# A change to a kernel

A Trainium2 kernel in raw Bass. Each change is traced through the code before it is run; then its result is given, and at the end why.

## The inputs

From the reference program:

~~~python
kernel_name = 'mk_gnn_preln_d2_gnn_r8_8e4a7e'
_drawn_inputs = setup_inputs
def setup_inputs(seed: int=0):
    np.random.seed(seed)
    _w = jnp.asarray
    def _rec_inputs():
        import jax
        import jax.numpy as jnp
        _gk = jax.random.key(seed)
        x = -0.0002117 + 1 * jax.random.normal(jax.random.fold_in(_gk, 1), (3125, 1024), jnp.float32)
        src = jax.random.randint(jax.random.fold_in(_gk, 2), (50000,), 0, 3125, jnp.int32)
        dst = jax.random.randint(jax.random.fold_in(_gk, 3), (50000,), 0, 3125, jnp.int32)
        _o = jnp.argsort(dst, stable=True)
        src = src[_o]
        dst = dst[_o]
        return (x, src, dst)
    x, src, dst = _rec_inputs()
    def _L0_gnn_setup():
        import jax, jax.numpy as jnp
        import numpy as np
        N = 3125
        E = 50000
        H = 4
        C = 256
        D_IN = 1024
        NEG_SLOPE = 0.2
        key = jax.random.key(seed)
        k1, k2, k3, k4, k5, k6 = jax.random.split(key, 6)
        x = jax.random.normal(k1, (N, D_IN), dtype=jnp.float32)
        edge_index = jax.random.randint(k2, (2, E), 0, N, dtype=jnp.int64)
        scale = 1.0 / np.sqrt(D_IN)
        W = jax.random.normal(k3, (D_IN, H * C), dtype=jnp.float32) * scale
        att_src = jax.random.normal(k4, (H, C), dtype=jnp.float32) * 0.1
        att_dst = jax.random.normal(k5, (H, C), dtype=jnp.float32) * 0.1
        bias = jax.random.normal(k6, (H * C,), dtype=jnp.float32) * 0.01
        return {'x': x, 'edge_index': edge_index, 'W': W, 'att_src': att_src, 'att_dst': att_dst, 'bias': bias}
    _L0_gnn_all = _L0_gnn_setup()
    _L0_gnn_in = {k: v for k, v in _L0_gnn_all.items() if k in ('W', 'att_src', 'att_dst', 'bias')}
    del _L0_gnn_all
    def _L1_gnn_setup():
        import jax, jax.numpy as jnp
        import numpy as np
        NEG_SLOPE = 0.1
        EPS = 1e-05
        key = jax.random.key(seed)
        k1, k2, k3, k4, k5 = jax.random.split(key, 5)
        N, E, DIN, DOUT = (1250, 20000, 1024, 1024)
        x = jax.random.normal(k1, (N, DIN), dtype=jnp.float32)
        W = jax.random.normal(k2, (DIN, DOUT), dtype=jnp.float32) * 0.02
        a = jax.random.normal(k3, (1, 2 * DOUT), dtype=jnp.float32) * 0.02
        src = jax.random.randint(k4, (E,), 0, N, dtype=jnp.int64)
        dst = jax.random.randint(k5, (E,), 0, N, dtype=jnp.int64)
        return {'x': x, 'W': W, 'a': a, 'src': src, 'dst': dst}
    _L1_gnn_all = _L1_gnn_setup()
    _L1_gnn_in = {k: v for k, v in _L1_gnn_all.items() if k in ('W', 'a')}
    del _L1_gnn_all
    return {'x': x, 'src': src, 'dst': dst, 'L0_gnn_W': _L0_gnn_in['W'], 'L0_gnn_att_src': _L0_gnn_in['att_src'], 'L0_gnn_att_dst': _L0_gnn_in['att_dst'], 'L0_gnn_bias': _L0_gnn_in['bias'], 'L1_gnn_W': _L1_gnn_in['W'], 'L1_gnn_a': _L1_gnn_in['a']}
def setup_inputs(seed=0):
    import zlib
    import numpy as np
    out = dict(_drawn_inputs(seed))
    spreads = {}
    factors = {'L0_gnn_bias': 7.729, 'L1_gnn_a': 4.539}
    for name, (base, spread) in spreads.items():
        noise = np.random.default_rng([zlib.crc32(name.encode()), seed]).standard_normal(out[name].shape)
        drawn = base * np.exp(spread * noise) if base else spread * noise
        out[name] = jnp.asarray(drawn.astype(out[name].dtype))
    for name, factor in factors.items():
        out[name] = (out[name] * factor).astype(out[name].dtype)
    return out
~~~

## The kernel

This version passes the check below. Parts that the changes do not touch are left out, as marked.

~~~python
from contextlib import ExitStack
import concourse.bass as bass
from concourse import mybir
F32 = mybir.dt.float32
F32R = mybir.dt.float32r
BF16 = mybir.dt.bfloat16
F16 = mybir.dt.float16
U32 = mybir.dt.uint32
I32 = mybir.dt.int32
ALU = mybir.AluOpType
ACT = mybir.ActivationFunctionType
AX_X = mybir.AxisListType.X
P = 128
N = 3125
D = 1024
H = 4
C = D // H
# ... lines 18 to 23 left out
TILES = -(-N // P)
NP = TILES * P
TAIL = N - (TILES - 1) * P
KC = D // P
HALF = 512
# ... lines 29 to 31 left out
GW = GT * P
# ... lines 33 to 39 left out
NWP = TILES * QW
RC = 5
OWN = RC - 1
# ... lines 43 to 51 left out
BLK = 392
EJ = 4
EQ = BLK // EJ
EPAD = BLK * P
CHUNKS = 28
CW = EPAD // CHUNKS
CB = BLK // CHUNKS
# ... lines 59 to 63 left out
RUN = P // RUNS
# ... lines 65 to 80 left out
    def then(ins, sem):
        seen[sem.name] = seen.get(sem.name, 0) + 1
        ins.then_inc(sem, 1)
        eng.wait_ge(sem, seen[sem.name])
    return then
def build(nc, x, src, dst, w0, att_src, att_dst, bias, w1, a1, out):
# ... lines 87 to 97 left out
    with ExitStack() as ctx:
        ident = ctx.enter_context(nc.sbuf_tensor("ident", [P, P], F32))
        flag = ctx.enter_context(nc.sbuf_tensor("flag", [1, 1], I32))
        with ExitStack() as sparse:
            def sb(name, shape, dt=F32):
                return sparse.enter_context(nc.sbuf_tensor(name, shape, dt))
# ... lines 104 to 131 left out
def lists_and_project(nc, x, src, dst, w0, att_src, att_dst, w1, a1, pack_d, last_d, win_d, va_d, list_d,
                      table0, ident, found, found_last, shift, idx0, idx0_last, idx0_first, idx0_last_first, loc0,
                      loc0_last, a_src, a_dst, iota, nid, near16):
    LEN = EJ * P
    AHEAD = 3
# ... lines 137 to 140 left out
    with ExitStack() as ctx:
        ctx.enter_context(nc.cleanup_on_exit())
        def sb(name, shape, dt=F32):
            return ctx.enter_context(nc.sbuf_tensor(name, shape, dt))
        def sem(name):
            return nc.alloc_semaphore("p_" + name)
        with ExitStack() as early:
# ... lines 148 to 155 left out
            sw_f = eb("sw_f", [EQ, LEN])
            pay_f = eb("pay_f", [EQ, LEN])
        w_low = sb("w0_low", [P, KC, D], F32R)
        w_high = sb("w0_high", [P, KC, D], F32R)
# ... lines 160 to 164 left out
        hT_high = [sb(f"hT_high{k}", [P, KC, P], F32R) for k in range(2)]
        hT_low = [sb("hT_low0", [P, KC, P], F32R)]
        with ExitStack() as early:
# ... lines 168 to 173 stand in the diff
        var = [sb(f"var_l0_{k}", [P, 1]) for k in range(2)]
        std = [sb(f"std_l0_{k}", [P, 1]) for k in range(2)]
        rstd = [sb(f"rstd_l0_{k}", [P, 1]) for k in range(2)]
        nbias = [sb(f"nbias_l0_{k}", [P, 1]) for k in range(2)]
        eps = sb("eps", [P, 1])
        tail_pack = sb("tail_pack", [TAIL_ROWS // 2, 2 * PULL], I32)
        last16 = sb("last16", [EQ, EJ, P // PULL], BF16)
        win16 = sb("win16", [EQ, LEN], BF16)
        chunk = [sb(f"chunk{k}", [NWP, CW], BF16) for k in range(AHEAD)]
        mine = [sb(f"mine{k}", [NWP, CW], F16) for k in range(2)]
        running = sb("running", [NWP, CW], F16)
        placed = [sb(f"placed{k}", [NWP, CW], F16) for k in range(2)]
        bases = sb("bases", [NWP, CHUNKS + 1])
        starts = sb("starts", [NWP, CHUNKS], U32)
        full = sb("full", [NWP, 1])
        sign = sb("sign", [P, 1])
        region0 = sb("region0", [P, 1])
# ... lines 191 to 198 left out
        ones16 = sb("ones16", [P, 1], F16)
        wid = sb("wid", [P, 1])
# ... lines 201 to 211 left out
        sw_T = sb("sw_T", [P, BLK], I32)
        pay_T = sb("pay_T", [P, BLK], I32)
        field_T = sb("field_T", [P, BLK], I32)
        win_T = sb("win_T", [P, BLK], F16)
# ... lines 216 to 231 left out
        nought = ctx.enter_context(nc.psum_tensor("nought", [P, HALF], F32))
        mm = ctx.enter_context(nc.psum_tensor("mm", [P, D], F32))
        small = ctx.enter_context(nc.psum_tensor("small", [P, HALF], F32))
        tp = [ctx.enter_context(nc.psum_tensor(f"tp{k}", [P, HALF], F32)) for k in range(2)]
        aux = [ctx.enter_context(nc.psum_tensor(f"aux{k}", [P, HALF], F32)) for k in range(2)]
        w_in = [sem(f"w_in{k}") for k in range(KC)]
        w_rounded = sem("w_rounded")
        w_split = sem("w_split")
# ... lines 240 to 245 left out
        va0_kept = sem("va0_kept")
# ... lines 247 to 255 left out
        h_used = sem("h_used")
        hT_done = sem("hT_done")
# ... lines 258 to 263 stand in the diff
        row_out = [sem(f"row_out{k}") for k in range(2)]
        pads_set = sem("pads_set")
# ... lines 266 to 278 left out
        parts_ready = sem("parts_ready")
        parts_turned = sem("parts_turned")
        parts_kept = sem("parts_kept")
# ... lines 282 to 291 left out
        chunk_in = [sem(f"chunk_in{k}") for k in range(AHEAD)]
        chunk_used = sem("chunk_used")
        scanned = sem("scanned")
        placed_done = sem("placed_done")
        ranked = sem("ranked")
# ... lines 297 to 310 left out
        near, inside, valid, idx_f = (lines[:, k * CAP:(k + 1) * CAP] for k in range(4))
        field = lines[:, 4 * CAP:5 * CAP].bitcast(I32)
# ... lines 313 to 319 stand in the diff
            own = next(g for g in (chunks_of(i) for i in range(-1, TILES)) if c in g)
            return own[0], own[-1] + 1
        def packed_at(c):
            n = c - group(c)[0]
            return aux[1][0:NWP, 2 * n * SPAN:2 * (n + 1) * SPAN]
        @block.sync
        def _(sp):
            def in_blocks(line, j, size=EQ):
                return line[j * EQ * P:(j * EQ + size) * P].rearrange("(q i) -> q i", i=P)
# ... lines 329 to 334 left out
            def load_chunk(c):
                if c == 0:
                    sp.wait_ge(win_out, 16 * EJ)
                if c >= AHEAD:
                    sp.wait_ge(chunk_used, c - AHEAD + 1)
                sp.dma_start(chunk[c % AHEAD][:, :], win_d[0:1, c * CW:(c + 1) * CW].to_broadcast([NWP, CW]))\
                    .then_inc(chunk_in[c % AHEAD], 16)
            load(0)
            sp.wait_ge(pads_set, 2)
            for e_sb, e_in in ((d_i, dst), (s_i, src)):
# ... lines 345 to 347 left out
                sp.dma_start(e_sb[0:whole, (EJ - 1) * P:LEN], in_blocks(e_in, EJ - 1, whole)).then_inc(edges_in, 16)
# ... lines 349 to 371 left out
            sp.wait_ge(last_out, 16 * EJ)
# ... lines 373 to 393 left out
        def _(pool):
            pool.memset(d_i[:, :], PAD_NODE).then_inc(pads_set, 1)
            pool.memset(s_i[:, :], PAD_NODE).then_inc(pads_set, 1)
            pool.memset(ident[:, :], 0.0).then_inc(ident_zero, 1)
# ... lines 398 to 417 left out
            def split_scores(i):
                k = i % 2
                parts16 = row[k][:, D + H:ROW0].bitcast(BF16).rearrange("p (h j) -> p h j", j=PARTS)
                pool.wait_ge(scores_kept, 2 * i + 2)
# ... lines 422 to 431 left out
            pool.wait_ge(pack_out, 16 * (EJ + 1))
            for j in range(1 + RUNS):
                cols = slice(OWN * P + (j - 1) * RUN, OWN * P + j * RUN) if j else slice(0, OWN * P)
# ... lines 435 to 446 left out
        def _(act):
# ... lines 448 to 468 left out
            def keep_transposed(i, k):
                act.wait_ge(h_used, 2 * i + k + 1)
                if i >= 2:
                    act.wait_ge(scored, i - 1)
                act.activation(hT_high[i % 2][:, k * half:(k + 1) * half, :].rearrange("p k n -> p (k n)"), tp[k][:, :],
                               ACT.Copy).then_inc(hT_done, 1)
            def keep_turned_w(c):
                for k in range(2):
# ... lines 477 to 479 left out
                    act.activation(wT[k][:, :], tp[k][:, :], ACT.Copy).then_inc(wT_kept, 1)
            def round_w(c):
                act.wait_ge(w_in[c], 16)
                if c == half:
                    act.wait_ge(last_done, 1)
                    act.wait_ge(pack_out, 16 * (EJ + 1))
                    act.wait_ge(win_done, 1)
                    act.wait_ge(parts_turned, 2)
                act.activation(w_high[:, c, :], w_sb[:, c, :], ACT.Copy).then_inc(w_rounded, 1)
            def keep_xp(i):
                k = i % 2
                act.wait_ge(mm_done, i + 1)
# ... lines 492 to 497 stand in the diff
                act.dma_start(rows(table0, i), row[i % 2][:, :]).then_inc(row_out[i % 2], 16)
# ... lines 499 to 501 left out
            keep_transposed(0, 0)
# ... lines 503 to 532 stand in the diff
                        .then_inc(list_kept, 1)
                    act.activation(loc0[:, :, :].rearrange("p c w -> p (c w)"), aux[1][:, 0:RC * NWP], ACT.Copy)\
                        .then_inc(list_kept, 1)
            act.wait_ge(va_turned, 1)
            act.activation(att_rows[:, :], aux[0][0:2 * KC, 0:P], ACT.Copy).then_inc(va_kept, 1)
# ... lines 538 to 541 left out
        def _(pe):
            def transpose_h(i, k):
# ... lines 544 to 549 left out
                for n in range(half):
                    c = k * half + n
                    last = pe.transpose(tp[k][:, n * P:(n + 1) * P], ht[i % 2][:, c * P:(c + 1) * P], ident[:, :])
                last.then_inc(h_used, 1)
            def multiply(i, part):
                k = i % 2
                pe.wait_ge(hT_done, 2 * i + part + 1)
# ... lines 557 to 585 stand in the diff
                          start=c == 0, stop=False, skip_group_check=True)
                last = pe.matmul(scores[:, 0:2 * H], hT_low[k][:, c, :], va0[:, c, 0, :], start=False, stop=c == KC - 1,
                                 skip_group_check=True)
                if c == KC - 1:
                    last.then_inc(scored, 1)
            def turn_w(c, k):
# ... lines 592 to 598 left out
                for n in range(half):
                    b = k * half + n
                    last = pe.transpose(tp[k][:, n * P:(n + 1) * P], w_sb[:, c, b * P:(b + 1) * P],
                                        ident[:, :])
                last.then_inc(wT_turned, 1)
            def apply_att(c, k):
                pe.wait_ge(wT_kept, 2 * c + k + 1)
                by_head = va_sums.rearrange("p (k j h) -> p k h j", k=KC, j=2)
                for n in range(half):
                    b = k * half + n
# ... lines 609 to 614 stand in the diff
                first, _ = group(c)
                if first >= 1:
                    pe.wait_ge(spread_done, first)
                for i in range(CB):
                    col = (c - first) * CB + i
                    last = pe.matmul(aux[0][:, col:col + 1], placed[c % 2][:, i * P:(i + 1) * P], ones16[0:NWP, :],
                                     start=True, stop=True)
                last.then_inc(ranked, 1)
            def pack_part(i, n):
                chunks = chunks_of(i - 3)
                count = len(chunks) * CB
# ... lines 626 to 637 left out
            def turn_lists(ranks, runs):
# ... lines 639 to 641 left out
                for n, (lists, shared) in enumerate(((idx_f, idx_f[:, OWN * P:CAP]), (near, from_back[:, :]))):
                    for c in range(RC):
                        last = pe.transpose(aux[n][:, c * NWP:(c + 1) * NWP],
                                            lists[:, c * P:(c + 1) * P] if c < OWN else shared, ident[0:NWP, 0:NWP])
                    last.then_inc(list_turned, 1)
                pe.wait_ge(list_kept, 2)
            pe.wait_ge(ident_set, 1)
            transpose_h(0, 0)
# ... lines 650 to 660 stand in the diff
            pe.wait_ge(att_kept, 1)
            for c in range(KC):
                for k in range(2):
# ... lines 664 to 675 stand in the diff
                for c in chunks_of(i - 1):
                    add_ranks(c)
# ... lines 678 to 681 left out
            pe.transpose(aux[0][0:2 * KC, 0:P], va[:, :], ident[:, :]).then_inc(va_turned, 1)
        @block.vector
        def _(dve):
# ... lines 685 to 694 left out
            def split_h(i, k):
                dve.wait_ge(hT_done, 2 * i + k + 1)
                part = slice(k * half, (k + 1) * half)
                dve.tensor_tensor(hT_low[i % 2][:, part, :].rearrange("p k n -> p (k n)"), tp[k][:, :],
                                  hT_high[i % 2][:, part, :].bitcast(F32).rearrange("p k n -> p (k n)"),
                                  ALU.subtract).then_inc(low_done, 1)
            def split_w(c):
                dve.wait_ge(w_rounded, c + 1)
                dve.wait_ge(wT_turned, 2 * c + 2)
                dve.tensor_tensor(w_low[:, c, :], w_sb[:, c, :], w_high[:, c, :].bitcast(F32),
                                  ALU.subtract).then_inc(w_split, 1)
            def split_va():
                dve.wait_ge(va0_kept, 1)
# ... lines 708 to 715 stand in the diff
            def split_edges():
                dve.wait_ge(edges_in, 160)
                then(dve.tensor_scalar(part_i[0][:, :], d_i[:, :], 5, None, ALU.logical_shift_right), part_done)
                dve.tensor_copy(last16[:, :, :].rearrange("q j r -> q (j r)"),
                                part_i[0][:, :].rearrange("q (r i) -> q r i", i=PULL)[:, :, PULL - 1])\
                    .then_inc(last_done, 1)
                then(dve.tensor_scalar(part_i[1][:, :], s_i[:, :], 5, None, ALU.logical_shift_right), part_done)
                dve.tensor_copy(win16[:, :], part_i[1][:, :]).then_inc(win_done, 1)
                dve.scalar_tensor_tensor(out=pack[:, :], in0=d_i[:, :], scalar=float(PAD_NODE + 1), in1=s_i[:, :],
                                         op0=ALU.mult, op1=ALU.add).then_inc(pack_done, 1)
                then(dve.tensor_scalar(part_i[2][:, :], s_i[:, :], PAIR - 1, None, ALU.bitwise_and), part_done)
                dve.tensor_copy(sw_f[:, :], part_i[1][:, :]).then_inc(parts_ready, 1)
                dve.scalar_tensor_tensor(out=pay_f[:, :], in0=d_i[:, :], scalar=2.0 * PAIR, in1=part_i[2][:, :],
                                         op0=ALU.mult, op1=ALU.add).then_inc(parts_ready, 1)
# ... lines 730 to 770 left out
            def fields():
                dve.wait_ge(parts_kept, 3)
                then(dve.tensor_scalar(field_T[:, :], pay_T[:, :], 10, None, ALU.logical_shift_right), field_math)
                then(dve.tensor_scalar(high_T[:, :], field_T[:, :], -1.0, float(FIELD - 1), ALU.mult, ALU.add),
                     field_math)
                then(dve.tensor_scalar(field_T[:, :], pay_T[:, :], FIELD - 1, None, ALU.bitwise_and), field_math)
                then(dve.tensor_scalar(low_T[:, :], field_T[:, :], -1.0, float(FIELD - 1), ALU.mult, ALU.add),
                     field_math)
                then(dve.tensor_scalar(field_T[:, :], sw_T[:, :], 1, None, ALU.bitwise_and), field_math)
                then(dve.tensor_scalar(way[:, :], field_T[:, :], -2.0, 1.0, ALU.mult, ALU.add), field_math)
                then(dve.tensor_scalar(way0[:, :], field_T[:, :], float(SPAN + 1), -1.0, ALU.mult, ALU.add),
                     field_math)
            def rank_chunk(c):
                dve.wait_ge(chunk_in[c % AHEAD], 16 * (c // AHEAD + 1))
                if c >= 2:
                    dve.wait_ge(placed_done, c - 1)
                then(dve.tensor_scalar(mine[c % 2][:, :], chunk[c % AHEAD][:, :], wid[0:NWP, :], None, ALU.is_equal),
                     chunk_used)
                if c >= 1:
                    dve.wait_ge(placed_done, c)
                then(dve.tensor_tensor_scan(running[:, :], mine[c % 2][:, :], nought[0:NWP, 0:1].to_broadcast([NWP, CW]),
                                            0.0, ALU.add, ALU.max), scanned)
                then(dve.scalar_tensor_tensor(out=bases[:, c + 1:c + 2], in0=running[:, CW - 1:CW],
                                              scalar=bases[:, c:c + 1], in1=full[:, :], op0=ALU.add, op1=ALU.min), scanned)
                then(dve.scalar_tensor_tensor(out=starts[:, c:c + 1], in0=bases[:, c:c + 1], scalar=sign[0:NWP, :],
                                              in1=region0[0:NWP, :], op0=ALU.mult, op1=ALU.add), scanned)
                if c >= 2:
                    dve.wait_ge(ranked, c - 1)
                dve.tensor_tensor(placed[c % 2][:, :], running[:, :], mine[c % 2][:, :], ALU.mult)\
                    .then_inc(placed_done, 1)
            def spread_chunk(c):
                k = c % 2
                first, end = group(c)
                cols = slice(c * CB, (c + 1) * CB)
                def along(line, n):
                    return line.rearrange("p (b o) -> p b o", o=1).to_broadcast([P, CB, n])
                def across(line, n):
                    return line.rearrange("p (a n) -> p a n", a=1).to_broadcast([P, CB, n])
# ... lines 809 to 812 left out
                dve.wait_ge(ranked, end)
# ... lines 814 to 854 left out
            then(dve.scalar_tensor_tensor(out=region0[:, :], in0=wid[:, :], scalar=float(REGION), in1=region0[:, :],
# ... lines 856 to 859 left out
            then(dve.tensor_copy(spots[:, :], iota[:, 0:SPAN]), consts)
            then(dve.tensor_scalar(shift[:, :], shift[:, :], float(WIN), None, ALU.mult), consts)
# ... lines 862 to 870 stand in the diff
            first_rows()
            for c in range(half, KC):
                split_w(c)
            split_va()
            fields()
# ... lines 876 to 894 stand in the diff
                if VA_STEP <= i and i - VA_STEP < KC:
                    score_w1(i - VA_STEP)
            keep_scores(TILES - 1)
            for c in chunks_of(TILES - 3):
                keep_run(c)
            merge_shared()
def attend(nc, x, bias, va_d, list_d, table0, table1, x1_d, al_d, ident,
# ... lines 902 to 905 left out
    with ExitStack() as ctx:
        ctx.enter_context(nc.cleanup_on_exit())
        def sb(name, shape, dt=F32):
            return ctx.enter_context(nc.sbuf_tensor(name, shape, dt))
        def sem(name):
            return nc.alloc_semaphore("a_" + name)
# ... lines 912 to 954 left out
        small = ctx.enter_context(nc.psum_tensor("small0", [P, HALF], F32))
# ... lines 956 to 999 left out
        scored = sem("scored1")
# ... lines 1001 to 1031 left out
        def _(sp):
            def load_rows(t):
                if t == TILES - 1:
                    sp.wait_ge(ring_free, RC * (TILES - 2) + 1)
                elif t >= 1:
                    sp.wait_ge(scored, 2 * t)
# ... lines 1038 to 1060 left out
            sp.dma_start(va_bc[:, :, :].rearrange("p j n -> p (j n)"),
                         flat(va_d).rearrange("(o n) -> o n", o=1).to_broadcast([P, 2 * D])).then_inc(consts_in, 16)
# ... lines 1063 to 1107 left out
        def _(act):
            def keep_scores(t, c):
                n = WIN * (QW if c < OWN else QP)
                act.wait_ge(turned_done, RC * t + c + 1)
                act.activation(score_T[0:n, c, :], turned[0:n, 0:P], ACT.Copy).then_inc(turned_kept, 1)
# ... lines 1113 to 1125 left out
            def normalise(t):
                act.wait_ge(norm_done, t + 1)
                if t >= 1:
                    act.wait_ge(row_out, 16 * t)
                    act.wait_ge(scored, 2 * t)
# ... lines 1131 to 1153 left out
            act.activation(own[0:TILES, 0:P], turned[0:TILES, 0:P], ACT.Copy).then_inc(al_kept, 1)
        @block.tensor
        def _(pe):
# ... lines 1157 to 1266 left out
            pe.wait_ge(scored, 2 * TILES)
            pe.wait_ge(turned_kept, RC * TILES)
            pe.transpose(turned[0:TILES, 0:P], al[:, :], ident[:, :]).then_inc(al_turned, 1)
        @block.vector
        def _(dve):
# ... lines 1272 to 1280 left out
            def find_members(t):
# ... lines 1282 to 1284 left out
                dve.tensor_scalar(member[:, :], absent[:, :], 0.0, None, ALU.is_equal).then_inc(member_done, 1)
            def mark(t):
# ... lines 1287 to 1289 left out
                dve.tensor_tensor(onehot[:, 0:OWN, :].rearrange("p c (q n) -> p c q n", q=QW),
# ... lines 1291 to 1293 left out
                                  .to_broadcast([P, OWN, QW, WIN]), ALU.is_equal).then_inc(onehot_done, 1)
                dve.tensor_tensor(onehot[:, OWN, :].rearrange("p (k n) -> p k n", k=QP),
                                  iota[:, :].rearrange("p (a n) -> p a n", a=1).to_broadcast([P, QP, PAIR]),
                                  loc0_last[:, QP * t:QP * t + QP].rearrange("p (k o) -> p k o", o=1)
                                  .to_broadcast([P, QP, PAIR]), ALU.is_equal).then_inc(onehot_done, 1)
# ... lines 1299 to 1326 left out
            def weigh(t):
                dve.wait_ge(onehot_done, 2 * t + 2)
                dve.wait_ge(e_done, t + 1)
                for c in range(RC):
# ... lines 1331 to 1333 left out
                    dve.tensor_tensor(weight[:, c, :].rearrange("p (q h n) -> p q h n", q=q, h=H),
                                      e[:, blocks(c), :].rearrange("p q (h o) -> p q h o", o=1).to_broadcast([P, q, H, n]),
                                      onehot[:, c, :].rearrange("p (q o n) -> p q o n", q=q, o=1)
                                      .to_broadcast([P, q, H, n]), ALU.mult).then_inc(weighed, 1)
# ... lines 1338 to 1345 left out
            def add_own(t):
# ... lines 1347 to 1351 left out
                for h in range(H):
                    cols = slice(h * C, (h + 1) * C)
# ... lines 1354 to 1356 left out
            def divide(t):
                for h in range(H):
                    cols = slice(h * C, (h + 1) * C)
# ... lines 1360 to 1414 left out
            dve.tensor_scalar(q_mask[:, 0:QW, :], q_iota[:, :, :], q_of[:, 0:1], None, ALU.is_equal).then_inc(consts, 1)
# ... lines 1416 to 1430 left out
            dve.tensor_copy(ident16[:, :], ident[:, :]).then_inc(consts, 1)
# ... lines 1432 to 1479 left out
def collect(nc, w1, table1, x1_d, al_d, ident, idx1, idx1_first, loc1, iota, out):
    RING = 5
    LASTS = 2
    AHEAD = 2
    EVEN = TAIL // 16 * 16
    with ExitStack() as ctx:
        ctx.enter_context(nc.cleanup_on_exit())
        def sb(name, shape, dt=F32):
            return ctx.enter_context(nc.sbuf_tensor(name, shape, dt))
        def sem(name):
            return nc.alloc_semaphore("c_" + name)
        ring = sb("ring1", [P, RING, QW, ROW])
        ring_last = sb("ring1_last", [P, LASTS, QP, ROW])
        w_high = sb("w1_high", [P, KC, D], F32R)
        w_low = sb("w1_low", [P, KC, D], F32R)
# ... lines 1495 to 1503 left out
        hT_high = sb("hT1_high", [P, KC, P], F32R)
        hT_low = sb("hT1_low", [P, KC, P], F32R)
# ... lines 1506 to 1511 left out
        mm = ctx.enter_context(nc.psum_tensor("mm_l1", [P, D], F32))
# ... lines 1513 to 1515 left out
        w_split = sem("w1_split")
# ... lines 1517 to 1562 left out
        def _(sp):
            def load_al(t):
                if t >= 2:
                    sp.wait_ge(added, RC * (t - 1))
                sp.dma_start(neg_al[t % 2][:, :], al_d[t:t + 1, :].to_broadcast([P, P])).then_inc(al_in[t % 2], 16)
            load_al(0)
            load_al(1)
            for c in range(KC):
                k = c % len(landing)
                if c >= len(landing):
                    sp.wait_ge(w_split, c - len(landing) + 1)
# ... lines 1574 to 1645 left out
        def _(pe):
# ... lines 1647 to 1673 left out
            def multiply(t, chunks):
                for c in chunks:
                    if c % half == 0:
                        pe.wait_ge(high_done, 2 * t + c // half + 1)
                        pe.wait_ge(low_done, 2 * t + c // half + 1)
                    if c == 0 and t >= 1:
                        pe.wait_ge(above_done, t)
                    if t == 0:
                        pe.wait_ge(w_split, KC)
                    for f in range(2):
                        cols = slice(f * HALF, (f + 1) * HALF)
                        pe.matmul(mm[:, cols], hT_high[:, c, :], w_high[:, c, cols], start=c == 0, stop=False)
                        pe.matmul(mm[:, cols], hT_high[:, c, :], w_low[:, c, cols], start=False, stop=False)
                        last = pe.matmul(mm[:, cols], hT_low[:, c, :], w_high[:, c, cols],
                                         start=False, stop=c == KC - 1)
                if chunks[-1] == KC - 1:
                    last.then_inc(projected, 1)
# ... lines 1691 to 1812 left out
def dense_project(nc, x, src, dst, w0, att_src, att_dst, table2, arow_d, ident, xp, a_src, a_dst, key):
    ctx = ExitStack()
    with ctx:
        def sb(name, shape, dt=F32):
            return ctx.enter_context(nc.sbuf_tensor("d_" + name, shape, dt))
        def sem(name):
            return ctx.enter_context(nc.semaphore("d_" + name))
# ... lines 1820 to 1838 left out
        mm = [ctx.enter_context(nc.psum_tensor(f"d_mm{k}", [P, D], F32)) for k in range(2)]
# ... lines 1840 to 1853 left out
        mm_done = sem("mm_done")
        xp_copied = sem("xp_copied")
        scored = sem("scored")
        scores_kept = sem("scores_kept")
# ... lines 1858 to 1896 left out
        def _(act):
# ... lines 1898 to 1904 left out
            def keep_transposed(i, k):
                act.wait_ge(h_used, i + 3)
                act.wait_ge(mm_done, i + 1)
                act.activation(hT[k][:, :, :].rearrange("p k n -> p (k n)"), tp[:, :], ACT.Copy)\
                    .then_inc(hT_done, 1)
            def keep_xp(i, k):
                act.wait_ge(scores_kept, 2 * i + 2)
                act.activation(xp[:, i, :, 0:C], mm[k][:, :].rearrange("p (h c) -> p h c", h=H), ACT.Copy)\
                    .then_inc(xp_copied, 1)
# ... lines 1914 to 1939 left out
        def _(dve):
# ... lines 1941 to 1956 left out
            def score(i, k):
                dve.wait_ge(mm_done, i + 3)
                for h in range(H):
                    for j in range(2):
                        dve.tensor_tensor_reduce(out=prod[:, :], in0=mm[k][:, h * C:(h + 1) * C],
                                                 in1=att_bc[:, j, h * C:(h + 1) * C], scale=1.0, scalar=0.0,
                                                 op0=ALU.mult, op1=ALU.add, accum_out=asd[k][:, j, h:h + 1])\
                            .then_inc(scored, 1)
                        dve.wait_ge(scored, i * (2 * H) + 2 * h + j + 1)
                dve.tensor_copy(a_src[:, bass.ds(i * H, H)], asd[k][:, 0, :]).then_inc(scores_kept, 1)
                dve.tensor_copy(a_dst[:, bass.ds(i * H, H)], asd[k][:, 1, :]).then_inc(scores_kept, 1)
# ... lines 1968 to 2012 left out
def dense_edges(nc, table, counts, ident, key):
    with ExitStack() as ctx:
        def sb(name, shape, dt=F32):
            return ctx.enter_context(nc.sbuf_tensor("d_" + name, shape, dt))
        def sem(name):
            return ctx.enter_context(nc.semaphore("d_" + name))
        zeros = sb("zeros", [P, NP])
        below = sb("below", [P, P])
        col = sb("col", [P, 1])
# ... lines 2022 to 2104 left out
def dense_attend(nc, table2, arow_d, trow_d, agg_d, ident, xp, a_src, a_dst):
    CW = 400
# ... lines 2107 to 2124 left out
    with ctx:
        def sb(name, shape, dt=F32):
            return ctx.enter_context(nc.sbuf_tensor("d_" + name, shape, dt))
        def sem(name):
            return ctx.enter_context(nc.semaphore("d_" + name))
# ... lines 2130 to 2319 left out
        def _(dve):
# ... lines 2321 to 2335 left out
            def finish_terms(g):
                mine = bass.ds(g * (GT * H), GT * H)
                done = [0]
                def then(ins):
                    ins.then_inc(t_math, 1)
                    done[0] += 1
                    dve.wait_ge(t_math, g * TM + done[0])
# ... lines 2343 to 2358 left out
            def score(g, n):
                h, s = divmod(n, TILES)
                dve.wait_ge(v_used, g * STEPS + n + 1)
                if s == 0:
                    dve.wait_ge(t12_in[h % 2], (g * (H // 2) + h // 2 + 1) * 16)
                dve.scalar_tensor_tensor(out=v[n % VS][:, :], in0=t12[h % 2][:, 0, :],
                                         scalar=steep[:, s * H + h:s * H + h + 1], in1=t12[h % 2][:, 1, :],
                                         op0=ALU.add, op1=ALU.max).then_inc(raw_done, 1)
# ... lines 2367 to 2414 left out
def dense_finish(nc, x, bias, w1, a1, agg_d, x1_d, alrow_d, low_d, ident, h2, al, ar):
    HC = KC // 2
    ctx = ExitStack()
    with ctx:
        def sb(name, shape, dt=F32):
            return ctx.enter_context(nc.sbuf_tensor("d_" + name, shape, dt))
        def sem(name):
            return ctx.enter_context(nc.semaphore("d_" + name))
        w_high = sb("w1_high", [P, KC, D], F32R)
        w_low = sb("w1_low", [P, KC, D], F32R)
# ... lines 2425 to 2429 left out
        hT_high = sb("h1T_high", [P, KC, P], F32R)
        hT_low = sb("h1T_low", [P, KC, P], F32R)
# ... lines 2432 to 2442 left out
        mm = [ctx.enter_context(nc.psum_tensor(f"d_mmb{k}", [P, D], F32)) for k in range(2)]
# ... lines 2444 to 2447 left out
        w_split = sem("w1_split")
# ... lines 2449 to 2467 left out
        scored = sem("scored1")
        scores_kept = sem("scores1_kept")
# ... lines 2470 to 2571 left out
        def _(dve):
# ... lines 2573 to 2597 left out
            def split_half(i, k, a):
                dve.wait_ge(hT_rounded, 2 * i + a + 1)
                cols = slice(a * HC, (a + 1) * HC)
# ... lines 2601 to 2604 left out
            def score(i, k, first=False):
                dve.wait_ge(h2_copied, i + 1)
                if not first:
                    dve.wait_ge(low_out, i * 16)
                for j in range(2):
                    if j == 1:
                        dve.wait_ge(scored, i * 2 + j)
                    dve.tensor_tensor_reduce(out=low[:, :], in0=mm[k][:, :], in1=a_bc[:, j, :], scale=1.0,
                                             scalar=0.0, op0=ALU.mult, op1=ALU.add,
                                             accum_out=alr[k][:, j:j + 1]).then_inc(scored, 1)
                dve.wait_ge(scored, i * 2 + 2)
                dve.tensor_tensor(low[:, :], mm[k][:, :], h2[:, bass.ds(i * D, D)].bitcast(F32), ALU.subtract)\
                    .then_inc(low_done, 1)
                dve.tensor_copy(al[:, bass.ds(i, 1)], alr[k][:, 0:1]).then_inc(scores_kept, 1)
                dve.tensor_copy(ar[:, bass.ds(i, 1)], alr[k][:, 1:2]).then_inc(scores_kept, 1)
                dve.wait_ge(scores_kept, 2 * i + 2)
# ... lines 2621 to 2654 left out
        def _(pe):
# ... lines 2656 to 2661 left out
            def project_half(i, k, a):
# ... lines 2663 to 2665 left out
                for c in range(a * HC, (a + 1) * HC):
                    for f in range(2):
                        cols = slice(f * HALF, (f + 1) * HALF)
# ... lines 2669 to 2687 left out
def dense_collect(nc, table2, alrow_d, x1_d, low_d, ident, h2, ar, out):
    STEPS = 2 * TILES
    WS = 5
# ... lines 2691 to 2697 left out
        def sb(name, shape, dt=F32):
            return ctx.enter_context(nc.sbuf_tensor("d_" + name, shape, dt))
        def sem(name):
            return ctx.enter_context(nc.semaphore("d_" + name))
# ... lines 2702 to 2706 left out
        w_high = [sb(f"w_high{k}", [P, GW], F32R) for k in range(WS)]
        w_low = [sb(f"w_low{k}", [P, GW], F32R) for k in range(WS)]
        h2_low = [sb(f"h2_low{k}", [P, HALF], F32R) for k in range(WS)]
        raw = [sb(f"raw{k}", [P, GW]) for k in range(2)]
# ... lines 2711 to 2847 left out
            def score(g, n):
                dt = n % TILES
                cols = bass.ds(g * GW, GW)
                dve.wait_ge(masked, g * STEPS + n + 1)
                dve.scalar_tensor_tensor(out=raw[n % 2][:, :], in0=neg_al[:, cols], scalar=steep_ar[:, dt:dt + 1],
                                         in1=neg_flat[:, cols], op0=ALU.add, op1=ALU.min).then_inc(raw_done, 1)
# ... lines 2854 to 2978 left out
~~~

## The check

Each version is built for the chip and then run in the instruction-level simulator with its race detector on. The run must end, and the outputs must be finite and agree with the reference within bounds. A version can fail by a data race, a semaphore race, a deadlock, NaN or inf, wrong values, a read of memory that it has not written, or a refusal by the build. The simulator fills memory that was never written with NaN and refuses most reads of bytes that still belong to an earlier tile.

## Change 1, to the kernel above

~~~diff
--- before.py
+++ after.py
@@ -168,6 +168,7 @@
             wT = [early.enter_context(nc.sbuf_tensor(f"wT{k}", [P, HALF], F32)) for k in range(2)]
         hT_low.append(sb("hT_low1", [P, KC, P], F32R))
         row = [sb(f"row_l0_{k}", [P, ROW0]) for k in range(2)]
+        raw = [sb(f"raw{k}", [P, 4 * H]) for k in range(2)]
         rest = sb("rest", [P, 2, H])
         unread = sb("unread", [P, D], BF16)
         shift_m = [sb(f"shift_m{k}", [P, 1]) for k in range(2)]
@@ -258,6 +259,7 @@
         mm_done = sem("mm_done")
         xp_copied = sem("xp_copied")
         scored = sem("scored")
+        raw_kept = sem("raw_kept")
         scores_kept = sem("scores_kept")
         score_split = sem("score_split")
         rest_done = sem("rest_done")
@@ -313,7 +315,7 @@
         last_bc = lines[:, 0:EPAD // PULL // 2].bitcast(BF16)
         scores = small[:, 0:4 * H]
         att_spread = small[:, 4 * H:4 * H + 2 * KC]
-        va_sums = mm[:, 0:KC * 2 * H]
+        va_sums = small[:, 4 * H + 2 * KC:4 * H + 2 * KC + KC * 2 * H]
         def chunks_of(i):
             return [c for c in range(CHUNKS) if c * (TILES - 1) // CHUNKS - 1 == i]
         def group(c):
@@ -492,6 +494,11 @@
                 if i >= 2:
                     act.wait_ge(row_out[k], 16 * (i // 2))
                 act.activation(row[k][:, 0:D], mm[:, :], ACT.Copy).then_inc(xp_copied, 1)
+            def keep_raw(i):
+                act.wait_ge(scored, i + 1)
+                if i >= 2:
+                    act.wait_ge(scores_kept, 2 * (i - 1))
+                act.activation(raw[i % 2][:, :], scores, ACT.Copy).then_inc(raw_kept, 1)
             def store_row(i):
                 act.wait_ge(xp_copied, i + 1)
                 act.wait_ge(score_split, (1 + PARTS) * (i + 1))
@@ -503,30 +510,33 @@
             keep_transposed(0, 1)
             act.wait_ge(att_turned, 1)
             act.activation(att_cols[:, :, :].rearrange("p j b -> p (j b)"), att_spread, ACT.Copy).then_inc(att_kept, 1)
-            act.wait_ge(parts_turned, 2)
-            act.activation(sw_T[:, :], aux[0][:, 0:BLK], ACT.Copy).then_inc(parts_kept, 1)
-            act.activation(win_T[:, :], aux[0][:, 0:BLK], ACT.Copy).then_inc(parts_kept, 1)
-            act.activation(pay_T[:, :], aux[1][:, 0:BLK], ACT.Copy).then_inc(parts_kept, 1)
             for c in range(KC):
                 keep_turned_w(c)
                 round_w(c)
                 if c == half - 1:
                     statistics(1)
                     normalise(1)
+            act.wait_ge(parts_turned, 2)
+            act.activation(sw_T[:, :], aux[0][:, 0:BLK], ACT.Copy).then_inc(parts_kept, 1)
+            act.activation(win_T[:, :], aux[0][:, 0:BLK], ACT.Copy).then_inc(parts_kept, 1)
+            act.activation(pay_T[:, :], aux[1][:, 0:BLK], ACT.Copy).then_inc(parts_kept, 1)
             act.wait_ge(wT_used, 2 * KC)
             act.activation(va0[:, :, 0, :], va_sums.rearrange("p (k s) -> p k s", k=KC), ACT.Copy).then_inc(va0_kept, 1)
             for i in range(TILES):
+                if i == 0:
+                    keep_xp(i)
                 if i + 1 < TILES:
                     keep_transposed(i + 1, 0)
+                    keep_transposed(i + 1, 1)
+                if i == 0:
+                    keep_raw(i)
                 if i + 2 < TILES:
                     statistics(i + 2)
-                if i + 1 < TILES:
-                    keep_transposed(i + 1, 1)
-                if i + 2 < TILES:
                     normalise(i + 2)
                 if i >= 1:
+                    keep_xp(i)
+                    keep_raw(i)
                     store_row(i - 1)
-                keep_xp(i)
                 if i == LIST_STEP + 1:
                     act.wait_ge(list_turned, 2)
                     act.activation(idx0[:, :, :].rearrange("p c w -> p (c w)"), aux[0][:, 0:RC * NWP], ACT.Copy)\
@@ -557,29 +567,30 @@
                 pe.wait_ge(low_done, 2 * i + part + 1)
                 if i >= 1:
                     pe.wait_ge(xp_copied, i)
-                elif part == 0:
-                    pe.wait_ge(va0_kept, 2)
                 for n in range(half):
                     c = part * half + n
-                    if i == 0:
-                        pe.wait_ge(w_split, c + 1)
-                    for f in range(2):
-                        cols = slice(f * HALF, (f + 1) * HALF)
-                        pe.matmul(mm[:, cols], hT_high[k][:, c, :], w_high[:, c, cols], start=c == 0, stop=False)
-                        pe.matmul(mm[:, cols], hT_high[k][:, c, :], w_low[:, c, cols], start=False, stop=False)
-                        last = pe.matmul(mm[:, cols], hT_low[k][:, c, :], w_high[:, c, cols],
-                                         start=False, stop=c == KC - 1)
-                    if c == KC - 1:
-                        last.then_inc(mm_done, 1)
+                    multiply_chunk(i, c)
                     if part == 0:
                         pack_part(i, n)
                     else:
                         score(i, n)
                         score(i, c)
+            def multiply_chunk(i, c):
+                k = i % 2
+                if i == 0:
+                    pe.wait_ge(w_split, c + 1)
+                for f in range(2):
+                    cols = slice(f * HALF, (f + 1) * HALF)
+                    pe.matmul(mm[:, cols], hT_high[k][:, c, :], w_high[:, c, cols], start=c == 0, stop=False)
+                    pe.matmul(mm[:, cols], hT_high[k][:, c, :], w_low[:, c, cols], start=False, stop=False)
+                    last = pe.matmul(mm[:, cols], hT_low[k][:, c, :], w_high[:, c, cols],
+                                     start=False, stop=c == KC - 1)
+                if c == KC - 1:
+                    last.then_inc(mm_done, 1)
             def score(i, c):
                 k = i % 2
                 if c == 0 and i >= 1:
-                    pe.wait_ge(scores_kept, 2 * i)
+                    pe.wait_ge(raw_kept, i)
                 elif c == 0:
                     pe.wait_ge(va0_kept, 2)
                 pe.matmul(scores, hT_high[k][:, c, :], va0[:, c, :, :].rearrange("p k s -> p (k s)"),
@@ -609,6 +620,13 @@
                     last = pe.matmul(by_head[:, c, b // 2, :], wT[k][:, n * P:(n + 1) * P], att_cols[:, :, b],
                                      start=b % 2 == 0, stop=b % 2 == 1, skip_group_check=True)
                 last.then_inc(wT_used, 1)
+            def turn_parts():
+                pe.wait_ge(parts_ready, 2)
+                for k, part in enumerate((sw_f, pay_f)):
+                    for j in range(EJ):
+                        last = pe.transpose(aux[k][:, j * EQ:(j + 1) * EQ], part[:, j * P:(j + 1) * P],
+                                            ident[0:EQ, 0:EQ])
+                    last.then_inc(parts_turned, 1)
             def add_ranks(c):
                 pe.wait_ge(placed_done, c + 1)
                 pe.wait_ge(parts_kept, 3)
@@ -650,11 +668,6 @@
             transpose_h(0, 1)
             pe.wait_ge(att_in, 32)
             pe.transpose(att_spread, att_rows[:, :], ident[0:2 * KC, 0:2 * KC]).then_inc(att_turned, 1)
-            pe.wait_ge(parts_ready, 2)
-            for k, part in enumerate((sw_f, pay_f)):
-                for j in range(EJ):
-                    last = pe.transpose(aux[k][:, j * EQ:(j + 1) * EQ], part[:, j * P:(j + 1) * P], ident[0:EQ, 0:EQ])
-                last.then_inc(parts_turned, 1)
             pe.wait_ge(consts, 1)
             turn_w(0, 0)
             turn_w(0, 1)
@@ -664,12 +677,19 @@
                     if c + 1 < KC:
                         turn_w(c + 1, k)
                     apply_att(c, k)
+                if c == 0:
+                    turn_parts()
+                multiply_chunk(0, c)
             for i in range(TILES):
                 for k in range(2):
                     if i + 1 < TILES:
                         transpose_h(i + 1, k)
-                for part in range(2):
-                    multiply(i, part)
+                if i == 0:
+                    for c in range(KC):
+                        score(0, c)
+                else:
+                    for part in range(2):
+                        multiply(i, part)
                 if i == LIST_STEP + 1:
                     turn_lists(1 + max(c for n in range(-1, i - 1) for c in chunks_of(n)),
                                1 + max(c for n in range(-1, i - 2) for c in chunks_of(n)))
@@ -708,8 +728,8 @@
                 dve.tensor_tensor(va0[:, :, 1, :], va_sums.rearrange("p (k s) -> p k s", k=KC),
                                   va0[:, :, 0, :].bitcast(F32), ALU.subtract).then_inc(va0_kept, 1)
             def keep_scores(i):
-                dve.wait_ge(scored, i + 1)
-                of_parts = scores.rearrange("p (k s) -> p s k", k=2)
+                dve.wait_ge(raw_kept, i + 1)
+                of_parts = raw[i % 2][:, :].rearrange("p (k s) -> p s k", k=2)
                 for j, to in enumerate((a_src, a_dst)):
                     dve.tensor_reduce(to[:, i, :], of_parts[:, j * H:(j + 1) * H, :], AX_X, ALU.add)\
                         .then_inc(scores_kept, 1)
@@ -862,9 +882,9 @@
             then(dve.tensor_scalar(node0[:, :], wid[:, :], float(WIN), None, ALU.mult), consts)
             then(dve.tensor_scalar(nid_i[:, :], wid_i[:, :], WIN - 1, None, ALU.bitwise_and), consts)
             then(dve.tensor_copy(nid[:, :], nid_i[:, :]), consts)
-            split_edges()
             for k in range(2):
                 split_h(0, k)
+            split_edges()
             for c in range(half):
                 split_w(c)
             rescale(1)
@@ -876,19 +896,20 @@
             for c in chunks_of(-1):
                 rank_chunk(c)
             for i in range(TILES):
-                for c in chunks_of(i - 2):
-                    spread_chunk(c)
                 if i >= 1:
                     keep_scores(i - 1)
                 if i + 1 < TILES:
                     split_h(i + 1, 0)
+                    split_h(i + 1, 1)
+                for c in chunks_of(i)[0:1]:
+                    rank_chunk(c)
                 if i + 2 < TILES:
                     rescale(i + 2)
-                if i + 1 < TILES:
-                    split_h(i + 1, 1)
                 for c in chunks_of(i - 3):
                     keep_run(c)
-                for c in chunks_of(i):
+                for c in chunks_of(i - 2):
+                    spread_chunk(c)
+                for c in chunks_of(i)[1:]:
                     rank_chunk(c)
                 if i == LIST_STEP:
                     list_by_dst()
~~~

### Trace

1. The diff in order.
 - Adds `raw[0..1]`, [P, 16] F32, 64 bytes per partition each.
 - Adds semaphore `raw_kept`.
 - `va_sums` moves from `mm` to `small` columns 32..95.
 - Adds ACT `keep_raw(i)`: `scores` (PSUM `small`) to `raw[i % 2]`.
 - ACT copies `sw_T`, `win_T`, `pay_T` after the W loop, and its tile loop is reordered.
 - `multiply_chunk` is split out of `multiply`, and the `va0_kept` wait before the products goes.
 - `score(i, 0)` waits `raw_kept`, not `scores_kept`.
 - `turn_parts` moves inside the PE W loop at c = 0, and tile 0 products run in that loop.
 - `keep_scores` reads `raw`.
 - DVE: `split_edges` follows `split_h(0, k)`. In the tile loop, `spread_chunk` moves from first to after `keep_run`; the first `rank_chunk` of `chunks_of(i)` moves ahead of `rescale`, and the rest stay last.

2. `va_sums` in `small`. The columns are scores 0..15, `att_spread` 16..31 and `va_sums` 32..95, all inside 512. A `start` matmul clears written-bits over the whole bank. Does that break another open group? Each pair b even/b odd in `apply_att` runs back to back. `att_spread` was read before `pe.wait_ge(att_kept, 1)`. The scores group opens only after `pe.wait_ge(va0_kept, 2)`, when both readers of `va_sums` are done. The tile 0 products accumulate in `mm`, which is two other banks. This closes.

3. Scores and `raw`. ACT reads `small` after `scored >= i+1`. PE writes it again in `score(i+1, 0)` after `raw_kept >= i+1`. `raw[i % 2]` is rewritten for i >= 2 after `scores_kept >= 2(i-1)`, meaning `keep_scores(i-2)` is complete. For i = 2 that is 2, from `keep_scores(0)`. DVE reads after `raw_kept >= i+1`. Every access to the bank is ordered.

4. Tile 0 products have lost the waits on `hT_done` and `low_done`. Who orders `hT_high[0]` and `hT_low[0]`? `split_h(0, k)` reads `tp[k]`, and `turn_w(0, k)` overwrites `tp[k]`. The waits of `turn_w` are left out. In addition, `w_split >= 1` comes from `split_w(0)`, issued on DVE after both `split_h(0, k)`, and the Trainium skill describes the ScalarE/VectorE queues as strict FIFO. The printed lines show no fault, though the exact wait is unseen.

5. W loop progress. At c = 0 PE does `turn_w(1, *)`, `apply_att(0, *)`, `turn_parts` (`parts_ready` 2, from `split_edges`), then waits `w_split` 1. `split_w(0)` needs `w_rounded` 1 and `wT_turned` 2, both available. At c = 3 `turn_w(4, *)` is issued before the `w_split` 4 wait. ACT `round_w(4)` needs `parts_turned` 2, which was issued at c = 0. At c = 7 `apply_att(7, *)` precedes the `w_split` 8 wait, so `wT_used` 16 is reachable. The `parts_kept` copies follow the ACT loop, and DVE asks for them only in `fields()`, after `split_w(7)`. There is no cycle here on the printed lines.

6. Tile loop, ACT against DVE. ACT `normalise(i+2)` needs `rescale(i+2)`, which DVE reaches after `keep_scores(i-1)`, `split_h(i+1, *)` and one `rank_chunk`. `keep_scores(i-1)` needs `raw_kept` i, from ACT trip i-1. `split_h(i+1, *)` needs the ACT copies made earlier in trip i. So the question is what `rank_chunk` waits for.

7. Chunk schedule. TILES = 25, CHUNKS = 28, and chunk c belongs to trip `c * 24 // 28 - 1`. Chunks 0 and 1 give -1; 2 gives 0; 3 gives 1; 4 gives 2; 5 gives 3; 6 gives 4 (144//28 = 5). 7 gives 5 (168//28 = 6), 8 gives 5 (192//28 = 6), 9 gives 6 (216//28 = 7). So `chunks_of(5)` = [7, 8] and `chunks_of(6)` = [9].

8. First trips. DVE trip 0: `rank_chunk(2)` waits `ranked` 1, from `add_ranks(0)` in PE trip 0, which needs `placed_done` 1 and `parts_kept` 3 and no spread (`first` = 0). DVE trip 1: `rank_chunk(3)` waits `ranked` 2, also from PE trip 0. Then `spread_chunk(0)` and `(1)` run. PE trip 1: `add_ranks(2)` waits `spread_done` 2, which arrives. DVE trip 2: `rank_chunk(4)` waits `ranked` 3, from PE trip 1. In single-chunk stretches the new order works.

9. Trip 5. `rank_chunk(7)` waits `ranked` 6, from `add_ranks(5)` in PE trip 4, whose `spread_done` 5 comes from `spread_chunk(4)` in DVE trip 4. Then `spread_chunk(5)` runs at DVE trip 5. `rank_chunk(8)`, which comes last, waits `ranked` 7, from `add_ranks(6)` in PE trip 5, which needs `spread_done` 6: `spread_chunk(5)` precedes it. Trip 5 closes.

10. Trip 6. DVE does `keep_scores(5)`, `split_h(7, *)`, then `for c in chunks_of(i)[0:1]: rank_chunk(c)` with c = 9. Inside it, `dve.wait_ge(ranked, c - 1)` asks for 8. `add_ranks` gives one increment per chunk (`last.then_inc(ranked, 1)`), so 8 needs `add_ranks(7)`. PE issues that in trip 6 (`for c in chunks_of(i - 1)` = [7, 8]). It opens with `first, _ = group(c)`, giving 7, and `pe.wait_ge(spread_done, first)`, so chunks 0..6 must be spread. Chunk 6 is in `chunks_of(4)`, spread by DVE in trip 6 by `for c in chunks_of(i - 2)`, which now stands after `rank_chunk(9)`.

11. Could another increment break that loop? The increment lines of `spread_done` are left out. The wait protects `aux[0]`, which `add_ranks` of a new group overwrites at column 0 and which `spread_chunk` reads, so `spread_done` 7 must mean seven spreads finished. By DVE trip 6 only chunks 0..5 are spread. DVE runs its stream in order and stops at the `ranked` wait; PE stops at the `spread_done` wait. The old order called `spread_chunk(6)` at the head of trip 6, before the `rank_chunk(9)` wait.

12. Remaining places. `keep_run(chunks_of(i-3))` waits on `pack_part` in the same PE trip, before `add_ranks`, so it adds no cycle in the trips walked. `store_row(i-1)` after `keep_raw(i)` needs `score_split`, which follows `keep_scores(i-1)` in DVE trip i. Growth of 128 bytes per partition is small.

13. Ranking. The cycle in trip 6 holds on every schedule: DVE in `rank_chunk(9)` waits for `ranked` 8, PE in `add_ranks(7)` waits for `spread_done` 7, and `spread_chunk(6)` sits behind the first wait. Nothing earlier on the printed lines fails. The forecast is a deadlock in the sparse projection phase.

Verdict before the run: it deadlocks (chance of passing: 4 in 100).

### Result

The version deadlocked.

~~~text
DeadlockException: Deadlock detected!
simulate(): machine quiescent with 34 timeline(s) still parked — deadlock:
  core 0 I-137: parked on SemWait { wait: SyncWait { sync_type: semaphore, id: 126, ant_name: Some("p_h_done"), wait_mode: sem_ge_imm, wait_value: Some(9), wait_reg: None }, receive_overhead_ns: 0 }
  core 0 I-2454: parked on SemWait { wait: SyncWait { sync_type: semaphore, id: 174, ant_name: Some("p_spread_done"), wait_mode: sem_ge_imm, wait_value: Some(7), wait_reg: None }, receive_overhead_ns: 29 }
  core 0 I-347: parked on SemWait { wait: SyncWait { sync_type: semaphore, id: 176, ant_name: Some("p_runs_done"), wait_mode: sem_ge_imm, wait
~~~

## Trying a fix

Step 10 found it: I-2454's wait for p_spread_done 7 is `add_ranks(7)`, blocked because `spread_chunk(6)` stands behind `rank_chunk(9)`. The p_h_done 9 and cut p_runs_done waits are likely downstream. Ranking must follow spreading; delaying the early rank keeps the scores, splits and `rescale` ahead.

~~~diff
--- before.py
+++ after.py
@@ -902,6 +902,4 @@
                     split_h(i + 1, 0)
                     split_h(i + 1, 1)
-                for c in chunks_of(i)[0:1]:
-                    rank_chunk(c)
                 if i + 2 < TILES:
                     rescale(i + 2)
@@ -910,5 +908,5 @@
                 for c in chunks_of(i - 2):
                     spread_chunk(c)
-                for c in chunks_of(i)[1:]:
+                for c in chunks_of(i):
                     rank_chunk(c)
                 if i == LIST_STEP:
~~~

In trip 6 `spread_chunk(6)` needs `ranked` 7 from PE trip 5, so `spread_done` 7 arrives before `rank_chunk(9)` waits. The trips after the later pairs, 12 and 18, close likewise. `rescale` and `keep_run` also precede the wait, so `turn_lists` cannot close a similar loop through them. No count or space changes. What remains is a hidden race or wait in the left-out list and row code, reached only after trip 6. Chance of passing: 80 in 100.

The patched version passed the check.

The run confirms that the deadlock is gone and shows no later fault; the patched version was not run on a chip. It is a cure that gives up the early rank. "Ranking must follow spreading" is too broad: by step 8 either order closes in single-chunk stretches. The row code is not reached only after trip 6: `store_row(0)` is issued in trip 1. The link to `p_h_done` and `p_runs_done`, and the claim about `turn_lists`, rest on left-out lines.

## Why change 1 failed

`rank_chunk(c)` waits for `ranked` c - 1 before it rewrites one of two `placed` buffers, and at the start of a group `add_ranks` waits for every earlier spread. In the trip after a pair, the second wait reaches the spread due in that same trip. An in-order engine has to issue that spread before it waits. In the earlier kernel `spread_chunk` headed the trip, which protected these waits.

By the code's semaphore waits, and the Trainium skill's "Debugging Trainium Hangs", which names unsatisfiable waits as a cause, a chip would hang too (not run).

The trace in hindsight. The forecast was right. Step 10 decided it, with steps 7 to 9 leading up to trip 6. Step 11 inferred the left-out increments of `spread_done`, and the parked wait supports it. The message is cut before any wait for `ranked` 8, so the DVE side of the cycle rests on the printed code and on the patched run. Step 6 took the link from `rescale` to `normalise` from left-out lines; the `p_h_done` wait is likely its trace. Step 4 rested partly on the unseen waits of `turn_w`, and step 12 on those of `keep_run` and the score split. The stop in trip 6 shows that the W loop of step 5 did not hang, but by itself settled nothing on later trips. The patched version, which keeps the W loop, the moved `va_sums` and `raw`, ran through them and passed.

To carry over. When calls in one engine's loop are reordered around a ring of buffers shared with another engine, walk the semaphore counts through every kind of trip, among them the first trip after one that handles two items. Here the count that the trip's first `rank_chunk` waits for rises by two there, from 6 to 8.
